# A change to a kernel

A Trainium2 kernel in raw Bass. Each change is traced through the code before it is run; then its result is given, and at the end why.

## The inputs

From the reference program:

~~~python
kernel_name = 'mk_perceiver_d2_seqx_r8_e2c65c'
~~~

The reference program's inputs, by name, type and shape:

~~~text
x: float32 [4, 128, 128]
ctx_1024: float32 [4, 2048, 128]
L0_xattn_Wq: float32 [128, 128]
L0_xattn_bq: float32 [128]
L0_xattn_Wk: float32 [128, 128]
L0_xattn_bk: float32 [128]
L0_xattn_Wv: float32 [128, 128]
L0_xattn_bv: float32 [128]
L0_xattn_Wo: float32 [128, 128]
L0_xattn_bo: float32 [128]
L0_attn_W_in: float32 [128, 512]
L0_attn_conv_w: float32 [256, 1, 4]
L0_attn_conv_b: float32 [256]
L0_attn_W_x: float32 [256, 40]
L0_attn_W_dt: float32 [8, 256]
L0_attn_b_dt: float32 [256]
L0_attn_A_log: float32 [256, 16]
L0_attn_D: float32 [256]
L0_attn_W_out: float32 [256, 128]
L0_ffn_w_gate: float32 [512, 128]
L0_ffn_w_up: float32 [512, 128]
L0_ffn_w_down: float32 [128, 512]
L1_xattn_Wg: float32 [128, 128]
L1_xattn_bg: float32 [128]
L1_xattn_Wo: float32 [128, 128]
L1_xattn_bo: float32 [128]
L1_attn_w_qkv: float32 [384, 128]
L1_attn_w_proj: float32 [128, 128]
L1_attn_b_proj: float32 [128]
L1_attn_rel_bias_table: float32 [32, 16]
L1_ffn_W1: float32 [512, 128]
L1_ffn_b1: float32 [512]
L1_ffn_W2: float32 [128, 512]
L1_ffn_b2: float32 [128]
~~~

## The kernel

This version passes the check below. Parts that the changes do not touch are left out, as marked.

~~~python
from contextlib import ExitStack
import concourse.bass as bass
from concourse import mybir
ALU = mybir.AluOpType
ACT = mybir.ActivationFunctionType
F32 = mybir.dt.float32
BF16 = mybir.dt.bfloat16
AX = mybir.AxisListType.X
P = 128
NB = 4
D = 128
T = NB * P
NH, HD = 16, 8
HG = 4
# ... lines 15 to 17 left out
DH = 2
NS = 16
DTR = 8
CONV = 4
INNER = 512
IC = INNER // P
NDA = 4
NBUCKET = 32
EPS = 1e-5
REGION = 15104
HIGHEST = 3.4e38
ROUND = 12582912.0
INV255 = 1.0 / 255.0
INV127 = 1.0 / 127.0
BC = 2 * NS
DBC = 3 * BC + DTR
EARLY = [("x", T), ("ident", P), ("wqT", D), ("wkT", D), ("wvT", D)]
COLS = [("bq", 1), ("bk", 1), ("bv", 1), ("head_mask", HG), ("conv_b", DH), ("b_dt", DH), ("d_skip", DH),
        ("a_log", DH * NS), ("b1", IC), ("bg", 1), ("one_hot", BC), ("woT", D), ("head_rows", D)]
LATE = [("w_in", 4 * P), ("w_x", DH * DBC), ("w_dt", DH * P), ("w_out", DH * D), ("w_gateT", INNER),
        ("w_upT", INNER), ("w_downT", INNER), ("w1T", INNER), ("w2T", INNER), ("wgT", D), ("wo1", D),
        ("wqkvT", 3 * D), ("w_projT", D), ("bias_table", NH), ("bias_hot", 2 * P)]
ROWS = ["bo0", "bo1", "b_proj", "b2"]
LAG = 2
INVERSE, INVERSE_T, VALUES, SCALE, PROJECT, ADD, RSTD, NORM, TURN = 6, 7, 8, 9, 10, 11, 11, 12, 13
def due(t, stage):
# ... lines 44 to 50 stand in the diff
FILLS = {"early_in": 20, "bc_parts": 16, "hidden": 12, "hidden_rest": 12, "swiglu_out": 4}
SSM_GROUPS = [(0, 2, [(0, 0), (0, 2 * P)], (1, 0)), (2, 3, [(2, 0), (2, P)], (2, 2 * P)),
              (3, 4, [(3, 0), (5, 0)], (4, 0))]
def places(fields):
    at, out = 0, {}
    for name, width in fields:
        out[name] = (at, at + width)
        at += width
    return out, at
def two_layers(nc, early, cols, late, rows, ctx_T, taps, ctx, out):
    st = ExitStack()
    with st:
        def sb(name, shape, dt=F32):
            return st.enter_context(nc.sbuf_tensor(name, shape, dt))
        def sem(name):
            return st.enter_context(nc.semaphore(name))
        ea, n_early = places(EARLY)
        co, n_cols = places(COLS)
        la, n_late = places(LATE)
        early_sb = sb("early_sb", [P, n_early])
        cols_sb = sb("cols_sb", [P, n_cols])
        late_sb = sb("late_sb", [P, n_late])
        rows_sb = sb("rows_sb", [P, len(ROWS), D])
        def E(name):
            return early_sb[:, ea[name][0]:ea[name][1]]
        def C(name, i=0, n=1):
            return cols_sb[:, co[name][0] + i:co[name][0] + i + n]
        def L(name):
            return late_sb[:, la[name][0]:la[name][1]]
        def row(name):
            return rows_sb[:, ROWS.index(name), :]
        ident = E("ident")
        ctx_T_sb = sb("ctx_T_sb", [P, NB, NC, P])
        ctx_sb = sb("ctx_sb", [P, NB, NC, D])
# ... lines 85 to 90 stand in the diff
        stats = sb("stats", [P, NB, 6])
        mv = sb("mv", [P, NB, 2])
        lnv = sb("lnv", [P, NB])
        rstd = sb("rstd", [P, NB])
        xn = sb("xn", [P, NB, D])
        xn_T = sb("xn_T", [P, T])
        ones = sb("ones", [P, P])
        eps_col = sb("eps_col", [P, 1])
        round_col = sb("round_col", [P, 1])
        ident_b = sb("ident_b", [P, P], BF16)
        one_hot_b = sb("one_hot_b", [P, BC], BF16)
        v_T = sb("v_T", [P, P])
        k_groups = sb("k_groups", [P, NG, T])
        v_heads = sb("v_heads", [P, NB, HG, NG, HG, HD])
        neg_max = sb("neg_max", [P, 4, HG])
        probs = sb("probs", [P, 4, HG, P])
        row_sum = sb("row_sum", [P, 2, NH])
# ... lines 108 to 111 left out
        region = sb("region", [P, REGION])
# ... lines 113 to 128 left out
        decay = turn("ssm", [NDA, T])
        wz = turn("heads", [2, HG, NG, HG, HD], at=used["ssm"])
        u = turn("ssm", [DH, T])
        gate = turn("ssm", [DH, T])
        bc_parts = sb("bc_parts", [3 * BC, T], BF16)
        delta = turn("ssm", [DH, T])
        du = turn("ssm", [DH, T])
        a_neg = sb("a_neg", [P, DH, NS])
# ... lines 137 to 139 left out
        used["ssm"] = loop_at + 4 * T
        sp = turn("ssm", [DH, 3, T])
        bc_rest = turn("ssm", [T])
        dt_low = turn("ssm", [T])
        state = turn("ssm", [3, T], at=loop_at)
        c_sb = turn("ssm", [2, T])
        read = turn("ssm", [3, T])
        skip = turn("skip", [DH, P], at=loop_at + 12 * T)
        y2 = turn("ssm", [DH, T])
        du_T = turn("ssm", [NB, DH, P])
        du_B = turn("ssm", [NB, DH, P])
        b_tok = sb("b_tok", [P, NB, NS])
# ... lines 152 to 155 left out
        q_heads = turn("heads", [HG, T], at=8960)
# ... lines 157 to 164 left out
        q_mul = sb("q_mul", [P, NB])
        q_gate = sb("q_gate", [P, NB])
        q_up = sb("q_up", [P, NB])
        q_rnd = turn("swiglu", [NB, D])
        xq = sb("xq", [P, NB, D], BF16)
        xq_T = sb("xq_T", [P, T], BF16)
# ... lines 171 to 175 left out
        h_mul = sb("h_mul", [P, NB])
        h_out = sb("h_out", [P, NB])
        h_rnd = turn("swiglu", [NB, INNER])
# ... lines 179 to 190 left out
        p2_T = turn("gated", [4, 4, P])
        mix_T = turn("gated", [2, P])
        g_T = turn("gated", [T])
        rel_bias = turn("gated", [NH, P])
        ext = sb("ext", [P, 2, 2, IC])
        ext_row = sb("ext_row", [2 * IC, 2])
        ident_255 = sb("ident_255", [2 * IC, 2 * IC])
        neg_round = sb("neg_round", [P, 1])
        rng = sb("rng", [P, 2, 2])
        zs = sb("zs", [P, 2, 8])
        t1 = turn("mlp", [T])
        t2 = turn("mlp", [T])
        h_T = turn("mlp", [IC, T])
        h_r1 = turn("mlp", [IC, T])
        h_r2 = turn("mlp", [IC, T])
        h_q = turn("mlp", [IC, T], BF16)
# ... lines 207 to 212 stand in the diff
            return n - sum(m < n for m in BY_PE)
        def late_proj(b):
            return bank[b - 2][:, 0:P]
        def sums_bank(v):
            return bank[2 if v == 2 * NB - 1 else 7]
        def turned_xn(n, b):
            at = bank[[7 - b % 2 * 4, 6 if b else 7, 5 + b % 2, 7 if b == 3 else b][n]]
            return at[:, 3 * P:4 * P] if n == 1 else at[:, b * P:b * P + P]
        def turned_xq(b):
            return bank[0 if b % 2 else 7][:, 0:P // 2].bitcast(BF16)
        def kv_bank(v, i):
            return bank[4 if v == 0 and i == 1 else 6]
        def v_tok_at(v):
            return bank[6 if v else 4][:, 2 * P:3 * P]
        names = """taps_in early_in cols_in late_in rows_in bias_out bias_in stored consts ones_set eps_set act_step dve_step
            pool_step w_red w_diag w_all w_scaled w_quant bias_vec bias_sb ln_mv ln_rstd xn xnT xnT_sb x_ready
# ... lines 229 to 240 stand in the diff
        block = st.enter_context(nc.Block())
        @block.sync
        def _(sp_):
            sp_.dma_start(early_sb[:, :], early).then_inc(S["early_in"], 16)
            for half, here in ((slice(0, NC // 2), ctx_T_in[0]), (slice(NC // 2, NC), ctx_T_rest_in)):
                sp_.dma_start(ctx_T_sb[:, 0, half, :], ctx_T[0][:, half, :]).then_inc(here, 16)
            sp_.dma_start(cols_sb[:, :], cols).then_inc(S["cols_in"], 16)
            for b in range(1, NB):
                sp_.dma_start(ctx_T_sb[:, b, :, :], ctx_T[b]).then_inc(ctx_T_in[b], 16)
            sp_.dma_start(rows_sb[:, :, :].rearrange("p r d -> p (r d)"),
                          rows.partition_broadcast(P)).then_inc(S["rows_in"], 16)
            sp_.dma_start(late_sb[:, :], late).then_inc(S["late_in"], 16)
# ... lines 253 to 260 stand in the diff
            sp_.wait_ge(S["x_ready"], 3 * NB)
            by_query = bass.AP(bias_dram, P - 1, [[REL + 1, P], [P * (REL + 2), NH], [1, P]])
            sp_.dma_start(rel_bias[:, :, :], by_query).then_inc(S["bias_in"], 16)
            for b in (0, 2):
                sp_.wait_ge(S["x_ready"], 5 * NB + b + 1)
                sp_.dma_start(out[b], X[6][:, b, :]).then_inc(S["stored"], 16)
            sp_.wait_ge(S["stored"], 16 * NB)
        @block.gpsimd
        def _(pool):
            steps = [0]
            def link(ins):
                done(ins, "pool_step")
                steps[0] += 1
                pool.wait_ge(S["pool_step"], steps[0])
            done(pool.memset(ones[:, :], 1.0), "ones_set")
            link(pool.memset(wz[:, :, :, :, :, :].rearrange("p i j g k d -> p (i j g k d)"), 0.0))
            done(pool.memset(v_heads[:, :, :, :, :, :].rearrange("p b j g k d -> p (b j g k d)"), 0.0), "pads")
            done(pool.memset(xn_pad[:, :, 0:CONV - 1], 0.0), "pads")
            done(pool.memset(decay[:, :, 0:T:P], 0.0), "pads")
# ... lines 280 to 284 left out
            def add_bias(i, name):
# ... lines 286 to 290 left out
                done(pool.tensor_tensor(xb[:, :, :], X[i], row(name)[:, None, :].to_broadcast([P, NB, D]), ALU.add),
# ... lines 292 to 295 left out
            for j in range(CONV):
                done(pool.tensor_tensor(w_tap[:, j, :], L("w_in")[:, 0:DH * P], w_tap[:, j, :], ALU.mult), "w_tap")
            pool.wait_ge(S["w_scaled"], 1)
            def quantise_weight(i):
                top_q = 1.0 if i < 3 else 127.0
                if i:
                    pool.wait_ge(S["w_quant"], i)
                link(pool.tensor_scalar(w_tmp[:, :], L(w_names[i]), w_inv[:, i:i + 1], ROUND, ALU.mult, ALU.add))
                link(pool.tensor_scalar(w_tmp[:, :], w_tmp[:, :], ROUND + top_q, ROUND - top_q, ALU.min, ALU.max))
                done(pool.tensor_scalar(wq[i][:, :], w_tmp[:, :], -ROUND, 1.0, ALU.add, ALU.mult), "w_quant")
            for i in range(3):
                quantise_weight(i)
            pool.wait_ge(S["dt_base"], 1)
            pool.wait_ge(S["sp_exp"], DH)
            done(pool.tensor_tensor(delta[:, 1, :], du[:, 1, :], sp[:, 1, 1, :], ALU.add), "delta_rest")
            pool.wait_ge(S["delta_rest"], 1)
            pool.wait_ge(S["u"], DH * len(SSM_GROUPS))
            done(pool.tensor_tensor(du[:, 1, :], delta[:, 1, :], u[:, 1, :], ALU.mult), "du_rest")
# ... lines 314 to 323 stand in the diff
            add_bias(4, "b_proj")
            add_bias(5, "b2")
        @block.scalar
        def _(act):
            steps = [0]
            def link(ins):
                done(ins, "act_step")
                steps[0] += 1
                act.wait_ge(S["act_step"], steps[0])
            def rsqrt_var(i, b):
                act.wait_ge(S["ln_mv"], NB * i + b + 1)
                link(act.activation(lnv[:, b:b + 1], mv[:, b, 1:2], ACT.Ln, bias=eps_col[:, :]))
                done(act.activation(rstd[:, b:b + 1], lnv[:, b:b + 1], ACT.Exp, scale=-0.5), "ln_rstd")
            def copy_xn_T(n, b):
                act.wait_ge(S["xnT"], NB * n + b + 1)
                dst = xn_pad[:, b, CONV - 1:] if n == 1 else xn_T[:, b * P:b * P + P]
                if n == 1:
                    act.wait_ge(S["pads"], 2)
                done(act.activation(dst, turned_xn(n, b), ACT.Copy), "xnT_sb")
# ... lines 343 to 371 left out
            def heads_out(v):
# ... lines 373 to 375 left out
                done(act.activation(o_T[:, :], bank[5][:, 0:P], ACT.Copy), "o_sb")
            def self_keys(b):
                act.wait_ge(S["kv_ps"], 2 * NB + 1 + b // (NB - 1))
                for g in range(NG):
                    rows = slice(32 * g, 32 * g + 32)
                    ins = act.activation(k_groups[rows, g, b * P:b * P + P], bank[6][rows, b * P:b * P + P], ACT.Copy)
                done(ins, "k_sb")
            def attention(ph):
                for t in range(STEPS[ph]):
                    if ph == 0 and t % NG == 3 and t // NG + 1 < NB:
                        keys(t // NG + 1)
                    if t < 4 * NB:
# ... lines 388 to 395 left out
                        for j in range(HG):
                            h = HG * g + j
                            ins = act.activation(probs[:, w % 4, j, :], src[:, j, :], ACT.Exp,
                                                 bias=neg_max[:, w % 4, j:j + 1], scale=1.0 if ph == 0 else -1.0,
                                                 accum_out=row_sum[:, v % 2, h:h + 1])
                        done(ins, "probs")
# ... lines 402 to 413 left out
                    if ph == 1 and t in (1, 4, LAST_QK + 1):
                        self_keys((1, 4, LAST_QK + 1).index(t) + 1)
# ... lines 416 to 430 left out
            done(act.activation(one_hot_b[:, :], C("one_hot", 0, BC), ACT.Copy), "consts")
            done(act.activation(ident_b[:, :], ident, ACT.Copy), "consts")
            done(act.activation(ident_255[:, :], ident[0:2 * IC, 0:2 * IC], ACT.Copy, scale=INV255), "consts")
            a_rates = a_neg[:, :, :].rearrange("p a n -> p (a n)")
            link(act.activation(a_rates, C("a_log", 0, DH * NS), ACT.Exp))
            done(act.activation(a_rates, a_rates, ACT.Copy, scale=-1.0), "a_neg")
# ... lines 437 to 439 left out
            gates(0)
            gates(1)
            channel_inputs(2)
            gates(2)
            for hf in range(DH):
                done(act.activation(skip[:, hf, :], ident, ACT.Copy, scale=C("d_skip", hf)), "skip")
            act.wait_ge(S["dbc_ps"], 1)
            done(act.activation(dt_low[96:96 + DTR, :], bank[6][96:96 + DTR, :], ACT.Copy), "dt_sb")
            done(act.activation(bc_parts[:, :], bank[6][0:3 * BC, :], ACT.Copy), "bc_hi")
            act.preload_act_table_set("natural_log_exp_and_others")
            for hf in range(DH):
                act.wait_ge(S["dt_ps"], hf + 1)
                done(act.activation(sp[:, hf, 0, :], bank[4 + hf][:, :], ACT.Abs, bias=C("b_dt", hf)), "sp_abs")
            for hf in range(DH):
                act.wait_ge(S["sp_abs"], hf + 1)
                link(act.activation(sp[:, hf, 2, :], sp[:, hf, 0, :], ACT.Exp, scale=-1.0))
# ... lines 456 to 483 stand in the diff
                if k >= NDA:
                    act.wait_ge(S["state"], k - NDA + 1)
                dst = decay[:, k % NDA, :].rearrange("p (b t) -> p b t", b=NB)[:, :, 1:]
                src = delta[:, hf, :].rearrange("p (b t) -> p b t", b=NB)[:, :, 1:]
# ... lines 488 to 500 stand in the diff
            for b in range(NB):
                act.wait_ge(S["q_mul"], b // 2 + 1)
                done(act.activation(q_rnd[:, b, :], xn[:, b, :], ACT.Identity, scale=q_mul[:, b:b + 1],
                                    bias=round_col[:, :]), "q_rnd")
            def copy_xq_T(b):
                act.wait_ge(S["xqT"], b + 1)
                done(act.activation(xq_T[:, b * P:b * P + P], turned_xq(b), ACT.Copy), "xqT_sb")
            def silu(b):
                act.wait_ge(S["q_gate"], 1)
                act.wait_ge(S["gate_ps"], b + 1)
                done(act.activation(sw[:, b, :], bank[1 + b % 2][:, :], ACT.Silu, scale=q_gate[:, b:b + 1]), "silu")
            def round_hidden(b):
                act.wait_ge(S["h_mul"], b // 2 + 1)
                done(act.activation(h_rnd[:, b, :], hid[:, b, :], ACT.Identity, scale=h_mul[:, b:b + 1],
                                    bias=round_col[:, :]), "h_rnd")
            def copy_hq_T(b):
                act.wait_ge(S["hqT"], b + 1)
                done(act.activation(hq_T[:, b].rearrange("p c t -> p (c t)"),
                                    bank[5 + b % 2][:, 0:256].bitcast(BF16), ACT.Copy), "hqT_sb")
            copy_xq_T(0)
            copy_xq_T(1)
            silu(0)
            silu(1)
            copy_xq_T(2)
            copy_xq_T(3)
            silu(2)
            silu(3)
# ... lines 528 to 536 left out
            def copy_g(b):
                act.wait_ge(S["g_ps"], b + 1)
                done(act.activation(g_T[:, b * P:b * P + P], bank[4 + b % 2][:, b * P:b * P + P], ACT.Copy),
# ... lines 540 to 552 left out
            def copy_mix(b):
# ... lines 554 to 556 left out
                done(act.activation(mix_T[:, b % 2, :], bank[6][:, (b % 2) * P:(b % 2) * P + P], ACT.Copy), "mix_sb")
# ... lines 558 to 579 left out
            for b in (2, 3):
                act.wait_ge(S["xn"], 5 * NB + b + 1)
                done(act.activation(X[5][:, b, :], late_proj(b), ACT.Copy), "x_ready")
            act.wait_ge(S["z_out"], 1)
            for c in range(IC):
                act.wait_ge(S["hid_ps"], c + 1)
                done(act.activation(h_T[:, c, :], bank[c][:, :], ACT.Gelu, scale=zs[:, 0, 5:6],
                                    bias=C("b1", c)), "hid_sb")
            act.wait_ge(S["z_inv"], 2)
            for c in range(IC - 1):
                done(act.activation(h_r1[:, c, :], h_T[:, c, :], ACT.Identity, scale=zs[:, 1, 1:2], bias=round_col[:, :]),
# ... lines 591 to 597 left out
        def _(dve):
# ... lines 599 to 614 left out
            def normed(i, b):
                dve.wait_ge(S["ln_rstd"], NB * i + b + 1)
                done(dve.tensor_scalar(xn[:, b, :], X[i][:, b, :], mv[:, b, 0:1], rstd[:, b:b + 1],
                                       ALU.subtract, ALU.mult), "xn")
# ... lines 619 to 630 left out
            def weight_sums():
# ... lines 632 to 634 left out
                link(dve.tensor_scalar(w_scale[:, 0:3], bank[6][:, 0:3], 1.0 / (INNER * D), 1e-5, ALU.mult, ALU.max))
                done(dve.tensor_scalar(w_diag[:, :], ident[0:2, 0:2], w_pair[:, 0:1], None, ALU.mult), "w_diag")
            def weight_inverses():
                dve.wait_ge(S["w_all"], 1)
                link(dve.tensor_scalar(w_scale[:, 3:5], bank[6][:, 8:10], INV127, 1e-8, ALU.mult, ALU.max))
                done(dve.reciprocal(w_inv[:, :], w_scale[:, :]), "w_scaled")
            def queries(ph, b):
# ... lines 642 to 644 left out
                for j in range(HG):
                    if ph == 0:
                        ins = dve.tensor_scalar(q_heads[:, j, cols], bank[5][:, cols], C("bq"), C("head_mask", j),
                                                ALU.add, ALU.mult)
                    else:
                        ins = dve.tensor_scalar(q_heads[:, j, cols], bank[5][:, cols], C("head_mask", j), None,
                                                ALU.mult)
# ... lines 652 to 658 left out
            def scaled(v):
# ... lines 660 to 663 left out
                done(dve.tensor_tensor(attn_T[:, v % 2, :], o_T[:, :], sums_bank(v)[:, P:2 * P], ALU.mult), "attn")
            def inverse(v):
                dve.wait_ge(S["probs"], 4 * v + 4)
# ... lines 667 to 678 left out
            def attention(ph):
                i_out = 1 if ph == 0 else 5
                for t in range(STEPS[ph]):
                    if t < 4 * NB:
# ... lines 683 to 689 left out
                        if ph == 0:
                            if w >= 4:
                                dve.wait_ge(S["probs"], w - 3)
                            done(dve.tensor_reduce(neg_max[:, w % 4, :], src, AX, ALU.max, negate=True), "neg_max")
                        else:
                            dve.wait_ge(S["bias_in"], 16)
                            dve.wait_ge(S["probs"], w - 2)
# ... lines 697 to 702 left out
                    if t in query_steps:
                        queries(ph, query_steps.index(t) + 1)
# ... lines 705 to 748 left out
            def affine_bounds(i, w):
                z = zs[:, i, :]
                at = mark(dve.tensor_scalar(z[:, 7:8], rng[:, i, 1:2], z[:, 1:2], 255.0, ALU.mult, ALU.mult))
                done(dve.tensor_tensor(z[:, 5:6], z[:, 0:1], w_scale[:, w:w + 1], ALU.mult), "z_out")
                after(at)
                link(dve.tensor_scalar(z[:, 2:3], z[:, 7:8], ROUND, ROUND, ALU.add, ALU.max))
                link(dve.tensor_scalar(z[:, 6:7], z[:, 2:3], ROUND + 255.0, -1.0, ALU.min, ALU.mult))
# ... lines 756 to 773 left out
            for rest, end in ((bank[6], 2 * BC), (bc_rest, BC)):
                link(dve.tensor_tensor(bc_rest[0:end, :], rest[0:end, :], bc_parts[0:end, :], ALU.subtract))
                done(dve.tensor_copy(bc_parts[0:end, :], bc_rest[0:end, :]), "bc_parts")
                dve.wait_ge(S["bc_parts"], 1 if end > BC else 2)
# ... lines 778 to 786 left out
            done(dve.tensor_tensor(du[:, 0, :], delta[:, 0, :], u[:, 0, :], ALU.mult), "du")
            def drive(k):
                n, hf = k // DH, k % DH
                dve.wait_ge(S["b_ps"], spreads_before(n) + 1)
                if k >= 3:
                    dve.wait_ge(S["state"], k - 2)
                if k == 2:
                    dve.wait_ge(S["b_tok"], 1)
                done(dve.tensor_tensor(bank[3 + k % 3][:, :], du[:, hf, :], bank[spread_bank(n)][:, :], ALU.mult), "drive")
            dve.wait_ge(S["du"], 1)
            drive(0)
            for k in range(NS * DH):
                if k == 1:
                    drive(2)
                    dve.wait_ge(S["du_rest"], 1)
                    drive(1)
                if k >= 2 and k + 1 < NS * DH and (k + 1) // DH not in BY_PE:
                    drive(k + 1)
                if k // DH in BY_PE:
                    dve.wait_ge(S["drive_pe"], DH * BY_PE.index(k // DH) + k % DH + 1)
                else:
                    dve.wait_ge(S["drive"], 3 if k == 1 else drives_before(k) + 1)
                dve.wait_ge(S["decay"], k + 1)
                if k >= 3:
                    dve.wait_ge(S["read"], k - 2)
                done(dve.tensor_tensor_scan(state[:, k % 3, :], decay[:, k % NDA, :], bank[3 + k % 3][:, :], 0.0,
# ... lines 813 to 821 stand in the diff
                dve.wait_ge(S["y"], DH * (NS - 1) + hf + 1)
                done(dve.tensor_tensor(y2[:, hf, :], bank[6 + hf][:, :], gate[:, hf, :], ALU.mult), "y2")
            for b in range(NB):
                dve.wait_ge(S["out_ps"], b + 1)
                done(dve.tensor_tensor(X[2][:, b, :], bank[b][:, 0:P], X[1][:, b, :], ALU.add), "x_ready")
                moments(2, b)
            def token_steps(src, size, step, inv, mul, pair, ready, between=()):
                cols = slice(2 * pair, 2 * pair + 2)
                between = list(between) + [None] * 3
                at = mark(dve.tensor_reduce(size[:, cols], src[:, cols, :], AX, ALU.max, apply_absolute_value=True))
                if between[0]:
                    between[0]()
                after(at)
                at = mark(dve.tensor_scalar(step[:, cols], size[:, cols], 1e-5, None, ALU.max))
                if between[1]:
                    between[1]()
# ... lines 838 to 842 left out
                done(dve.tensor_scalar(mul[:, cols], inv[:, cols], 127.0, None, ALU.mult), ready)
# ... lines 844 to 846 left out
            token_steps(xn, q_abs, q_step, q_inv, q_mul, 0, "q_mul",
                        [lambda: normed(2, 2), lambda: normed(2, 3)])
            dve.wait_ge(S["xn"], 3 * NB)
            token_steps(xn, q_abs, q_step, q_inv, q_mul, 1, "q_mul")
            dve.wait_ge(S["w_scaled"], 1)
            done(dve.tensor_scalar(q_gate[:, :], q_step[:, :], w_scale[:, 0:1], INV127, ALU.mult, ALU.mult), "q_gate")
            link(dve.tensor_scalar(q_up[:, :], q_step[:, :], w_scale[:, 1:2], INV127, ALU.mult, ALU.mult))
            for b in range(NB):
                dve.wait_ge(S["q_rnd"], b + 1)
                done(dve.tensor_scalar(xq[:, b, :], q_rnd[:, b, :], -ROUND, None, ALU.add), "xq")
            def hidden(b):
                dve.wait_ge(S["silu"], b + 1)
                dve.wait_ge(S["up_ps"], b + 1)
                done(dve.scalar_tensor_tensor(hid[:, b, :], bank[3 + b % 2][:, :], q_up[:, b:b + 1], sw[:, b, :],
                                              ALU.mult, ALU.mult), "hid")
            def rounded(b):
                dve.wait_ge(S["h_rnd"], b + 1)
                done(dve.tensor_scalar(hq[:, b, :], h_rnd[:, b, :], -ROUND, None, ALU.add), "hq")
# ... lines 865 to 867 left out
            token_steps(hid, h_abs, h_step, h_inv, h_mul, 0, "h_mul", [lambda: hidden(2)])
            hidden(3)
            dve.wait_ge(S["hid"], NB)
            token_steps(hid, h_abs, h_step, h_inv, h_mul, 1, "h_mul", [lambda: rounded(0), lambda: rounded(1)])
            link(dve.tensor_scalar(h_out[:, :], h_step[:, :], w_scale[:, 2:3], INV127, ALU.mult, ALU.mult))
            rounded(2)
            rounded(3)
            for b in range(NB):
                dve.wait_ge(S["down"], b + 1)
                done(dve.scalar_tensor_tensor(X[3][:, b, :], bank[7 if b % 2 else 0][:, 0:D], h_out[:, b:b + 1],
                                              X[2][:, b, :], ALU.mult, ALU.add), "x_ready")
# ... lines 879 to 890 left out
            def finish_gated(b):
# ... lines 892 to 896 left out
                done(dve.scalar_tensor_tensor(X[4][:, b, :], bank[7][:, 128 + (b % 2) * P:256 + (b % 2) * P],
                                              inv[:, b:b + 1], xb[:, b, :], ALU.mult, ALU.add), "x_ready")
# ... lines 899 to 929 left out
            def late_normed(b):
                dve.wait_ge(S["ln_rstd"], 5 * NB + b + 1)
                done(dve.tensor_scalar(xn[:, b, :], late_proj(b), mv[:, b, 0:1], rstd[:, b:b + 1],
                                       ALU.subtract, ALU.mult), "xn")
# ... lines 934 to 950 left out
            rounded_at = mark(dve.tensor_scalar(t1, bank[6][:, :], zs[:, 0, 1:2], ROUND, ALU.mult, ALU.add))
# ... lines 952 to 962 left out
            last = IC - 1
            rounded_at = mark(dve.tensor_scalar(h_r1[:, last, :], h_T[:, last, :], zs[:, 1, 1:2], ROUND,
                                                ALU.mult, ALU.add))
            affine_bounds(1, 4)
            def clip(c):
                if c == last:
# ... lines 969 to 972 left out
                return done(ins, "h_clip") if c == last else mark(ins)
# ... lines 974 to 976 left out
            clip(last)
# ... lines 978 to 984 left out
            for b in range(NB):
                dve.wait_ge(S["down8"], b + 1)
                done(dve.scalar_tensor_tensor(X[6][:, b, :], bank[3 + b][:, 0:D], zs[:, 1, 5:6], xb[:, b, :],
                                              ALU.mult, ALU.add), "x_ready")
        @block.tensor
        def _(pe):
            def mm(dst, lhsT, rhs, start=True, stop=True):
                return pe.matmul(dst, lhsT, rhs, start=start, stop=stop)
            def turn_xn(i, n, b):
# ... lines 994 to 1006 left out
                done(pe.transpose(turned_xn(n, b), xn[:, b, :], ident), "xnT")
            def keep_warm(n, at):
                for _ in range(n):
                    mm(bank[at][:, 0:2 * P], ones[:, :].bitcast(BF16)[:, 0:P], ones[:, :].bitcast(BF16))
            def keys_values(v, i):
# ... lines 1012 to 1015 left out
                for j in range(HG):
                    pe.wait_ge(ctx_T_rest_in if v == 0 and j >= HG // 2 else ctx_T_in[v], 16)
                    for g in range(NG):
                        ins = mm(kv_bank(v, i)[32 * g:32 * g + 32, i * P:i * P + P],
# ... lines 1020 to 1022 left out
            def turn_values(v):
                pe.wait_ge(S["k_sb"], v + 1)
                pe.wait_ge(S["vT_sb"], v + 1)
                done(pe.transpose(v_tok_at(v), v_T[:, :], ident), "v_tok_ps")
            def weight_sums():
# ... lines 1028 to 1031 left out
                mm(bank[6][:, 0:3], ones[:, :], w_red[:, 0:3])
                pe.transpose(bank[6][0:2, P:2 * P], w_red[:, 3:5], ident)
                done(mm(bank[6][0:NH, 2 * P:4 * P], L("bias_table")[0:NBUCKET, :], L("bias_hot")[0:NBUCKET, :]), "bias_vec")
            def spread_maxima():
                pe.wait_ge(S["w_diag"], 1)
                done(mm(bank[6][:, 8:10], ones[0:2, :], w_diag[:, :]), "w_all")
            def channels(i, part):
# ... lines 1039 to 1041 left out
                if part == "gates":
                    for hf in range(DH):
                        ins = mm(bank[gate_bank][:, at + hf * n:at + hf * n + n],
# ... lines 1045 to 1048 left out
                conv_bank, col = conv_at[part]
                for j in range(CONV):
                    ins = mm(bank[conv_bank][:, col:col + n], w_tap[:, j, part * P:part * P + P],
                             xn_pad[:, b0:b1, j:j + P], j == 0, j == CONV - 1)
                done(ins, "conv_ps")
            def self_queries_keys(b0, b1):
# ... lines 1055 to 1059 left out
                done(mm(bank[5][:, cols], L("wqkvT")[:, 0:D], xn_T[:, cols]), "q_ps")
                done(mm(bank[6][:, cols], L("wqkvT")[:, D:2 * D], xn_T[:, cols]), "kv_ps")
            def self_values():
                pe.wait_ge(S["xnT_sb"], 4 * NB)
                for b in range(NB):
                    ins = mm(bank[7][:, b * P:b * P + P], xn_T[:, b * P:b * P + P], L("wqkvT")[:, 2 * D:3 * D])
                done(ins, "v_ps")
            def turn_probs(w):
                pe.wait_ge(S["probs"], w + 1)
# ... lines 1069 to 1072 left out
                for j in range(HG):
                    ins = pe.transpose(bank[3 + w % 2][:, j * P:j * P + P], probs[:, w % 4, j, :], ident)
                done(ins, "probs_T_ps")
            def turn_inverse(ph, b):
# ... lines 1077 to 1086 left out
                done(pe.transpose(sums_bank(v)[0:NH, 0:P], inv_sum[:, v % 2, :], ident), "invT_ps")
            def heads(ph, b):
# ... lines 1089 to 1096 left out
                for j in range(HG):
                    for g in range(NG):
                        ins = mm(bank[5][32 * g:32 * g + 32, 0:P],
# ... lines 1100 to 1102 left out
            def spread_inverse(ph, b):
                v = ph * NB + b
                pe.wait_ge(S["invT_sb"], v + 1)
                done(mm(sums_bank(v)[:, P:2 * P], C("head_rows", 0, D)[0:NH, :], inv_T[:, :]), "spread_ps")
            def attention(ph):
                w_o = C("woT", 0, D) if ph == 0 else L("w_projT")
                for t in range(STEPS[ph]):
                    if t < 4 * NB:
# ... lines 1111 to 1116 left out
                        if t >= 3:
                            pe.wait_ge(S["probs" if ph == 0 else "neg_max"], ph * 16 + t - 2)
                        for j in range(HG):
                            ins = mm(bank[t % 3][:, j * P:j * P + P],
# ... lines 1121 to 1127 left out
                    if ph == 0 and t == 1:
                        pe.wait_ge(S["xnT_sb"], NB)
                        done(mm(bank[5][:, P:T], E("wqT"), xn_T[:, P:T]), "q_ps")
# ... lines 1131 to 1145 left out
                    if ph == 0:
                        for group, part in CHANNELS.get(t, ()):
                            channels(group, part)
# ... lines 1149 to 1154 left out
                    if due(t, PROJECT) is not None:
                        v = ph * NB + due(t, PROJECT)
                        pe.wait_ge(S["attn"], v + 1)
                        done(mm(bank[5][:, 2 * P:3 * P], attn_T[:, v % 2, :], w_o), "proj")
# ... lines 1159 to 1169 left out
            done(mm(bank[5][:, 0:P], E("wqT"), xn_T[:, 0:P]), "q_ps")
            keys_values(0, 0)
            attention(0)
            for part in (0, 1, "gates"):
                channels(2, part)
            for i, (b0, b1, _, _) in enumerate(SSM_GROUPS):
                cols = slice(b0 * P, b1 * P)
                for hf in range(DH):
                    pe.wait_ge(S["u"], DH * i + hf + 1)
                    ins = mm(bank[6][0:DBC, cols], L("w_x")[:, hf * DBC:(hf + 1) * DBC], u[:, hf, cols],
                             hf == 0, hf == DH - 1)
            done(ins, "dbc_ps")
            pe.wait_ge(S["dt_sb"], 1)
            for hf in range(DH):
                done(mm(bank[4 + hf][:, :], L("w_dt")[96:96 + DTR, hf * P:hf * P + P], dt_low[96:96 + DTR, :]), "dt_ps")
            keep_warm(FILLS["bc_parts"], 7)
# ... lines 1186 to 1201 stand in the diff
                        bc_parts[:, :]), "c_ps")
            def tokens_of_b():
                pe.wait_ge(S["dt_base"], 1)
                for b in range(NB):
                    for hf in range(DH):
                        ins = mm(bank[5][:, b * NS:b * NS + NS], u[:, hf, b * P:b * P + P],
                                 L("w_x")[:, hf * DBC:hf * DBC + NS], hf == 0, hf == DH - 1)
                done(ins, "b_tok_ps")
            def turn_du(hf):
                if hf:
                    pe.wait_ge(S["duT_sb"], hf)
                else:
                    pe.wait_ge(S["drive"], 2 * DH)
                for b in range(NB):
                    ins = pe.transpose(bank[1][:, b * P:b * P + P], du[:, hf, b * P:b * P + P], ident)
# ... lines 1217 to 1226 stand in the diff
            spread_b(1)
# ... lines 1228 to 1233 stand in the diff
                n, hf = k // DH, k % DH
                if k in (2, 4):
                    turn_du(k // 2 - 1)
                if hf == 0 and n + 2 < NS and n != 1:
                    spread_b(n + 2)
                    spread_c(n + 2)
                elif k == 3:
                    spread_b(3)
                    spread_c(3)
                if (k + 3) // DH in BY_PE:
                    drive(k + 3)
                if k == NS * DH - 1:
                    pe.wait_ge(S["read_last"], 1)
                else:
                    pe.wait_ge(S["read"], k + 1)
                done(mm(bank[6 + hf][:, :], ident, read[:, k % 3, :], False, n == NS - 1), "y")
            for hf in range(DH):
                pe.wait_ge(S["y2"], hf + 1)
                for b in range(NB):
                    ins = mm(bank[b][:, 0:P], y2[:, hf, b * P:b * P + P],
                             L("w_out")[:, hf * D:hf * D + D], hf == 0, hf == DH - 1)
                    if hf == DH - 1:
                        done(ins, "out_ps")
            def turn_xq(b):
                pe.wait_ge(S["xq"], b + 1)
                if b >= 2:
                    pe.wait_ge(S["xqT_sb"], b - 1)
                done(pe.transpose(turned_xq(b), xq[:, b, :], ident_b[:, :]), "xqT")
            def gate_up(b):
                pe.wait_ge(S["w_quant"], 2)
                pe.wait_ge(S["xqT_sb"], b + 1)
                if b >= 2:
                    pe.wait_ge(S["silu"], b - 1)
                done(mm(bank[1 + b % 2][:, :], xq_T[:, b * P:b * P + P], wq[0][:, :]), "gate_ps")
                if b >= 2:
                    pe.wait_ge(S["hid"], b - 1)
                done(mm(bank[3 + b % 2][:, :], xq_T[:, b * P:b * P + P], wq[1][:, :]), "up_ps")
# ... lines 1271 to 1278 left out
            def down(b):
# ... lines 1280 to 1283 left out
                for c in range(IC):
                    ins = mm(bank[7 if b % 2 else 0][:, 0:D], hq_T[:, b, c, :], wq[2][:, c * P:c * P + P],
# ... lines 1286 to 1306 left out
            def gated_queries(b):
# ... lines 1308 to 1310 left out
                done(mm(bank[4 + b % 2][:, b * P:b * P + P], L("wgT"), xn_T[:, b * P:b * P + P]), "g_ps")
            def gated_scores(b, g):
                if b >= 1:
                    pe.wait_ge(S["p2"], 4 * (b - 1) + g + 1)
                done(mm(bank[g][:, :], g_T[:, b * P:b * P + P],
                        ctx_T_sb[:, b, 4 * g:4 * g + 4, :].rearrange("p c k -> p (c k)")), "g_scores")
            def mix(b, g):
# ... lines 1318 to 1322 left out
                for c in range(4):
                    ins = mm(bank[6][:, (b % 2) * P:(b % 2) * P + P], ctx_sb[:, b, HG * c + g, :], p2_T[:, w % 4, c, :],
                             g == 0 and c == 0, g == 3 and c == 3)
                done(ins, "mix")
            def project_mix(b):
# ... lines 1328 to 1332 left out
                done(mm(bank[7][:, 128 + (b % 2) * P:256 + (b % 2) * P], mix_T[:, b % 2, :], L("wo1")), "fin")
# ... lines 1334 to 1343 left out
            for b in range(NB):
                ins = mm(bank[7][:, b:b + 1], xn_T[:, b * P:b * P + P], C("bg"))
# ... lines 1346 to 1349 left out
            for b in range(NB):
                for g in range(4):
# ... lines 1352 to 1355 left out
                    for c in range(4):
                        ins = pe.transpose(bank[4 + w % 2][:, c * P:c * P + P], p2[:, b % 2, g, c * P:c * P + P], ident)
# ... lines 1358 to 1371 left out
            def late_project(b):
# ... lines 1373 to 1375 left out
                mm(late_proj(b), ident, xb[:, b, :], True, False)
                pe.wait_ge(S["attn"], v + 1)
                done(mm(late_proj(b), attn_T[:, v % 2, :], L("w_projT"), False, True), "proj")
            def turn_last_xn(b):
                pe.wait_ge(S["xn"], 5 * NB + b + 1)
                ins = pe.transpose(bank[6][:, b * P:b * P + P], xn[:, b, :], ident)
                if b == NB - 1:
                    done(ins, "xnT_all")
            def extremes(i):
                pe.wait_ge(S["ext"], NB + i)
                done(pe.transpose(bank[7][0:2 * IC, 384:512], ext[:, i, :, :].rearrange("p m c -> p (m c)"), ident),
                     "ext_ps")
                pe.wait_ge(S["ext_row"], i + 1)
                done(mm(bank[7][:, 256:256 + 2 * IC], ext_row[:, i:i + 1].to_broadcast([2 * IC, P]), ident_255[:, :]),
# ... lines 1390 to 1406 left out
            for c in range(IC):
                done(mm(bank[c][:, :], wq[3][:, c * P:c * P + P], xq_T[:, :]), "hid_ps")
            extremes(1)
            for i, c in enumerate((0, 1, IC - 1, 2)):
# ... lines 1411 to 1414 left out
                for b in range(NB):
                    ins = mm(bank[3 + b][:, 0:D], h_q[:, c, b * P:b * P + P], wq[4][:, c * P:c * P + P],
# ... lines 1417 to 1431 left out
def packed(inputs):
# ... lines 1433 to 1440 left out
    def col(v):
        return v.reshape(-1, P).T
    head_mask = np.zeros((P, HG), np.float32)
    one_hot = np.zeros((P, BC), np.float32)
    for p in range(P):
        head_mask[p, p // HD % HG] = HD ** -0.5
        if p < 3 * BC:
            one_hot[p, p % BC] = 1.0
# ... lines 1449 to 1453 left out
    early = {"x": a["x"].transpose(1, 0, 2).reshape(P, T), "ident": np.eye(P, dtype=np.float32),
             "wqT": a["L0_xattn_Wq"].T, "wkT": a["L0_xattn_Wk"].T, "wvT": a["L0_xattn_Wv"].T}
    cols = {"bq": col(a["L0_xattn_bq"]), "bk": col(a["L0_xattn_bk"]), "bv": col(a["L0_xattn_bv"]), "head_mask": head_mask,
# ... lines 1457 to 1459 left out
            "woT": a["L0_xattn_Wo"].T, "head_rows": head_rows}
    late = {"w_in": a["L0_attn_W_in"], "w_x": by_chunk(w_x), "w_dt": rows_of(a["L0_attn_W_dt"], 96),
            "w_out": by_chunk(a["L0_attn_W_out"]), "w_gateT": a["L0_ffn_w_gate"].T, "w_upT": a["L0_ffn_w_up"].T,
            "w_downT": by_chunk(a["L0_ffn_w_down"].T), "w1T": a["L1_ffn_W1"].T, "w2T": by_chunk(a["L1_ffn_W2"].T),
            "wgT": a["L1_xattn_Wg"].T, "wo1": a["L1_xattn_Wo"], "wqkvT": a["L1_attn_w_qkv"].T,
            "w_projT": a["L1_attn_w_proj"].T, "bias_table": rows_of(a["L1_attn_rel_bias_table"]), "bias_hot": buckets()}
    rows = [a[n] for n in ("L0_xattn_bo", "L1_xattn_bo", "L1_attn_b_proj", "L1_ffn_b2")]
    context = a["ctx_1024"]
    return {
# ... lines 1469 to 1473 left out
        "taps": np.ascontiguousarray(a["L0_attn_conv_w"].reshape(DH * P, CONV).T.reshape(-1)),
        "ctx": np.ascontiguousarray(context),
    }
def kernel(**inputs):
# ... lines 1478 to 1481 left out
    args = [nc.dram_tensor(n, a.shape, mybir.dt.from_np(a.dtype), kind="ExternalInput").ap() for n, a in arrays.items()]
    out = nc.dram_tensor("out", (NB, P, D), F32, kind="ExternalOutput").ap()
# ... lines 1484 to 1486 left out
~~~

## The check

Each version is built for the chip and then run in the instruction-level simulator with its race detector on. The run must end, and the outputs must be finite and agree with the reference within bounds. A version can fail by a data race, a semaphore race, a deadlock, NaN or inf, wrong values, a read of memory that it has not written, or a refusal by the build. The simulator fills memory that was never written with NaN and refuses most reads of bytes that still belong to an earlier tile.

## Change 1, to the kernel above

~~~diff
--- before.py
+++ after.py
@@ -44,7 +44,8 @@
     b = (t - stage) // NG
     return b if (t - stage) % NG == 0 and 0 <= b < NB else None
 STEPS = NG * (NB - 1) + TURN + 1, 4 * NB
-BY_PE = tuple(range(5, NS, 2))
+BY_PE = tuple(n for n in range(5, NS) if n % 4)
+C_ROWS = 3
 WEIGHTS = 9
 LAST_TURN, LAST_QK = 2, 6
 CHANNELS = {17: [(0, 0)], 18: [(0, 1)], 23: [(0, "gates"), (1, "gates")], 25: [(1, 0), (1, 1)]}
@@ -85,6 +86,7 @@
         bias_vec = sb("bias_vec", [NH, 2 * P])
         REL = 2 * P - 1
         bias_dram = nc.dram_tensor("bias_scratch", (NH, P * (REL + 2)), F32)
+        c_dram = nc.dram_tensor("c_scratch", (NS, T), F32)
         X = [E("x").rearrange("p (b d) -> p b d", b=NB)]
         X += [sb(f"x{i}", [P, NB, D])[:, :, :] for i in range(1, 7)]
         xb = sb("xb", [P, NB, D])
@@ -207,6 +209,14 @@
         bank = [st.enter_context(nc.psum_tensor(f"bank{i}", [P, 512], F32)) for i in range(8)]
         def spread_bank(n):
             return 1 if n == 1 else 0
+        def c_at(n):
+            return c_sb[:, n % 4, :] if n % 4 < 2 else probs[:, n % 4 - 2].rearrange("p h k -> p (h k)")
+        def du_B_at(n, b):
+            if BY_PE.index(n) % 2:
+                return probs[:, 2 + b // 2, 2 * (b % 2):2 * (b % 2) + DH, :]
+            return du_B[:, b]
+        def c_rows_until(n):
+            return 16 * ((n - C_ROWS) // 4 + 1)
         def drives_before(k):
             return k - DH * sum(n < k // DH for n in BY_PE)
         def spreads_before(n):
@@ -229,12 +239,13 @@
             xb_ready q_ps q_heads wz kv_ps k_first k_sb vT_sb v_tok_ps v_ps v_sb scores neg_max probs probs_T_ps
             probs_T_sb pv inv_sum invT_ps invT_sb spread_ps o_sb attn proj gates_ps conv_ps w_tap u gate_sb dbc_ps
             bc_hi bc_parts dt_sb dt_ps sp_abs sp_exp dt_base delta delta_rest du du_rest read_last skip a_neg pads k_pads b_ps c_ps c_sb
-            decay drive drive_pe b_tok_ps b_tok duT duT_sb du_B state read y y2 out_ps q_mul q_rnd h_mul h_rnd xq q_gate xqT xqT_sb gate_ps up_ps silu
+            decay drive drive_pe b_tok_ps b_tok duT duT_sb du_B c_rows c_out state read y y2 out_ps q_mul q_rnd h_mul h_rnd xq q_gate xqT xqT_sb gate_ps up_ps silu
             hid hq hqT hqT_sb down g_ps g_sb g_scores c_gate_ps c_gate row_max shift p2 p2T p2T_sb mix mix_sb
             fin ext ext_ps ext_row rng z_inv z_out xnT_all xq8 hid_ps hid_sb h_round h_clip h_q h_q_last down8""".split()
         S = {n: sem("s_" + n) for n in names}
         ctx_T_in = [sem(f"s_ctx_T_in{b}") for b in range(NB)]
         ctx_T_rest_in = sem("s_ctx_T_rest_in")
+        c_in = [sem(f"s_c_in{i}") for i in range(4)]
         ctx_in = [sem(f"s_ctx_in{b}") for b in range(NB)]
         def done(ins, name):
             return ins.then_inc(S[name], 1)
@@ -253,8 +264,15 @@
             sp_.dma_start(w_tap[:, :, :].rearrange("p j c -> p (j c)"), taps.partition_broadcast(P)).then_inc(S["taps_in"], 16)
             for b in range(NB):
                 sp_.dma_start(ctx_sb[:, b, :, :], ctx[b].rearrange("(p r) d -> p r d", r=NC)).then_inc(ctx_in[b], 16)
+            sp_.wait_ge(S["c_rows"], 1)
+            sp_.dma_start(c_dram[:, :], bc_rest[2 * BC + NS:3 * BC, :]).then_inc(S["c_out"], 16)
+            sp_.wait_ge(S["c_out"], 16)
+            for n in range(C_ROWS, NS):
+                if n >= 4:
+                    sp_.wait_ge(S["read"], DH * (n - 3))
+                every = bass.AP(c_dram, n * T, [[0, P], [1, T]])
+                sp_.dma_start(c_at(n), every).then_inc(c_in[n % 4], 16)
             sp_.wait_ge(S["bias_sb"], 1)
-            sp_.wait_ge(S["state"], 2)
             skewed = bass.AP(bias_dram, 0, [[P * (REL + 2), NH], [REL + 2, P], [1, REL]])
             sp_.dma_start(skewed, bias_vec[:, None, 0:REL].to_broadcast([NH, P, REL])).then_inc(S["bias_out"], 16)
             sp_.wait_ge(S["bias_out"], 16)
@@ -314,10 +332,13 @@
             for k in range(NS * DH - 1):
                 n = k // DH
                 pool.wait_ge(S["state"], k + 1)
-                pool.wait_ge(S["c_sb"], n + 1)
+                if n < C_ROWS:
+                    pool.wait_ge(S["c_sb"], n + 1)
+                else:
+                    pool.wait_ge(c_in[n % 4], c_rows_until(n))
                 if k >= 3:
                     pool.wait_ge(S["y"], k - 2)
-                done(pool.tensor_tensor(read[:, k % 3, :], state[:, k % 3, :], c_sb[:, n % 2, :], ALU.mult), "read")
+                done(pool.tensor_tensor(read[:, k % 3, :], state[:, k % 3, :], c_at(n), ALU.mult), "read")
             for i in (3, 4):
                 quantise_weight(i)
             add_bias(3, "bo1")
@@ -456,28 +477,25 @@
                 done(act.activation(sp[:, hf, 1, :], sp[:, hf, 2, :], ACT.Ln, bias=1.0), "sp_exp")
             def copy_c(n):
                 act.wait_ge(S["c_ps"], n + 1)
-                if n >= 2:
-                    act.wait_ge(S["read"], DH * (n - 1))
-                done(act.activation(c_sb[:, n % 2, :], bank[2][:, :], ACT.Copy), "c_sb")
+                done(act.activation(c_at(n), bank[2][:, :], ACT.Copy), "c_sb")
             def copy_du_T(hf):
                 act.wait_ge(S["duT"], hf + 1)
                 done(act.activation(du_T[:, :, hf, :], bank[1][:, :].rearrange("p (b c) -> p b c", b=NB), ACT.Copy),
                      "duT_sb")
-            def scale_du(n):
+            def scale_du(n, part):
                 i = BY_PE.index(n)
-                if i:
-                    act.wait_ge(S["drive_pe"], DH * i)
+                if i >= 2:
+                    act.wait_ge(S["drive_pe"], DH * (i - 1))
                 else:
                     act.wait_ge(S["b_tok"], 1)
                     act.wait_ge(S["duT_sb"], DH)
-                for b in range(NB):
-                    ins = act.activation(du_B[:, b].rearrange("p h c -> p (h c)"), du_T[:, b].rearrange("p h c -> p (h c)"),
-                                         ACT.Copy, scale=b_tok[:, b, n:n + 1])
+                for b in (2 * part, 2 * part + 1):
+                    ins = act.activation(du_B_at(n, b), du_T[:, b], ACT.Copy, scale=b_tok[:, b, n:n + 1])
                 done(ins, "du_B")
             act.wait_ge(S["a_neg"], 1)
             for k in range(NS * DH):
                 n, hf = k // DH, k % DH
-                if hf == 0 and n:
+                if hf == 0 and 0 < n < C_ROWS:
                     copy_c(n)
                 if n == 0:
                     act.wait_ge(S["delta_rest" if hf else "delta"], 1)
@@ -488,13 +506,14 @@
                 done(act.activation(dst, src, ACT.Exp, scale=a_neg[:, hf, n:n + 1]), "decay")
                 if k == 0:
                     copy_c(0)
+                    done(act.activation(bc_rest[2 * BC:3 * BC, :], bank[6][2 * BC:3 * BC, :], ACT.Copy), "c_rows")
                     act.wait_ge(S["b_tok_ps"], 1)
                     done(act.activation(b_tok[:, :, :].rearrange("p b n -> p (b n)"), bank[5][:, 0:NB * NS], ACT.Copy),
                          "b_tok")
                 if k in (5, 6):
                     copy_du_T(k - 5)
-                if hf == DH - 1 and n + 1 in BY_PE:
-                    scale_du(n + 1)
+                if n + 1 in BY_PE:
+                    scale_du(n + 1, hf)
             for b in range(NB):
                 rsqrt_var(2, b)
             act.preload_act_table_set("silu_and_others")
@@ -813,9 +832,9 @@
                                             ALU.mult, ALU.add), "state")
             last = NS * DH - 1
             dve.wait_ge(S["state"], last + 1)
-            dve.wait_ge(S["c_sb"], NS)
+            dve.wait_ge(c_in[(NS - 1) % 4], c_rows_until(NS - 1))
             dve.wait_ge(S["y"], last - 2)
-            done(dve.tensor_tensor(read[:, last % 3, :], state[:, last % 3, :], c_sb[:, (NS - 1) % 2, :], ALU.mult),
+            done(dve.tensor_tensor(read[:, last % 3, :], state[:, last % 3, :], c_at(NS - 1), ALU.mult),
                  "read_last")
             dve.wait_ge(S["gate_sb"], len(SSM_GROUPS))
             for hf in range(DH):
@@ -1186,16 +1205,19 @@
             pe.wait_ge(S["bc_parts"], 2)
             pe.wait_ge(S["consts"], 2)
             def spread_b(n):
+                if n in BY_PE:
+                    return
                 if n == 2:
                     pe.wait_ge(S["drive"], DH + 1)
                 elif n > 2:
                     pe.wait_ge(S["drive"], drives_before(DH * n))
                 else:
                     pe.wait_ge(S["gate_sb"], len(SSM_GROUPS))
-                if n not in BY_PE:
-                    done(mm(bank[spread_bank(n)][:, :], one_hot_b[0:3 * BC, n:n + 1].to_broadcast([3 * BC, P]),
-                            bc_parts[:, :]), "b_ps")
+                done(mm(bank[spread_bank(n)][:, :], one_hot_b[0:3 * BC, n:n + 1].to_broadcast([3 * BC, P]),
+                        bc_parts[:, :]), "b_ps")
             def spread_c(n):
+                if n >= C_ROWS:
+                    return
                 if n >= 1:
                     pe.wait_ge(S["c_sb"], n)
                 done(mm(bank[2][:, :], one_hot_b[0:3 * BC, NS + n:NS + n + 1].to_broadcast([3 * BC, P]),
@@ -1217,10 +1239,10 @@
                 done(ins, "duT")
             def drive(k):
                 n, hf = k // DH, k % DH
-                pe.wait_ge(S["du_B"], BY_PE.index(n) + 1)
+                pe.wait_ge(S["du_B"], 2 * BY_PE.index(n) + 2)
                 pe.wait_ge(S["state"], k - 2)
                 for b in range(NB):
-                    ins = pe.transpose(bank[3 + k % 3][:, b * P:b * P + P], du_B[:, b, hf, :], ident)
+                    ins = pe.transpose(bank[3 + k % 3][:, b * P:b * P + P], du_B_at(n, b)[:, hf, :], ident)
                 done(ins, "drive_pe")
             spread_b(0)
             spread_c(0)
@@ -1228,6 +1250,7 @@
             tokens_of_b()
             spread_c(1)
             pe.wait_ge(S["skip"], DH)
+            pe.wait_ge(S["c_rows"], 1)
             for hf in range(DH):
                 mm(bank[6 + hf][:, :], skip[:, hf, :], u[:, hf, :], True, False)
             for k in range(NS * DH):
~~~

### Trace

1. The hunks, in order.
   - `BY_PE` becomes 5,6,7,9,10,11,13,14,15; `C_ROWS = 3` is new.
   - `c_dram` (16 x 512 fp32 in DRAM) is new.
   - `c_at`, `du_B_at` and `c_rows_until` put C slots in `c_sb[0..1]` and `probs[0..1]`, and a second du_B in `probs[2..3]`.
   - Semaphores `c_rows`, `c_out` and four `c_in` are new.
   - The sync queue stores C rows, reloads them broadcast, and loses `wait_ge(S["state"], 2)`.
   - Pool reads `c_at(n)`, waiting on `c_sb` or `c_in`.
   - ACT: `copy_c` loses its read wait, `scale_du` is split in two, and a copy of bank 6 rows 64:96 to `bc_rest` is added.
   - DVE: the last read waits on `c_in[3]`.
   - PE: `spread_b` and `spread_c` return early, `drive` waits for `2*idx+2`, and a `c_rows` wait precedes the skip matmuls.

2. C rows: do partitions 80..95 hold C in full fp32? `one_hot[p, p % BC] = 1.0` for p < 96 and the three-part bf16 split require three copies of the 32 B/C rows in bank 6. The split's first `bc_parts` copy takes rows 0:96, and its remainders use only rows 0:64. The old C spread used column `NS + n`, so in the third copy C row n sits at 64+16+n = 80+n. The store `bc_rest[2 * BC + NS:3 * BC, :]` is rows 80..95, 16 rows, matching `c_dram`. ACT writes rows 64..95 first, and `c_rows` gates the store. The values are fp32, no less precise than the split.

3. Does the ACT read of bank 6 meet another engine? DVE reads bank 6 rows 0:64 for the split. PE waits `bc_parts` 2 before `spread_c(0)`, and ACT's `copy_c(0)` waits `c_ps` 1 before the new copy, so DVE is finished. The next PE writer of bank 6 is the skip matmul, behind `pe.wait_ge(S["c_rows"], 1)`. ACT's copy needs nothing issued after that wait, so no cycle arises. The Trainium skill's PSUM page treats simultaneous access to one bank and quadrant by two engines as an error; these two waits prevent it.

4. Is `bc_rest` overlaid? From the printed turns, `sp` spans loop_at+4T..10T, `bc_rest` 10T..11T, `dt_low` 11T..12T. `state` restarts at loop_at with 3T, so `c_sb` would span 3T..5T and `read` 5T..8T; `skip` starts at 12T and the rest follow it. The body of `turn` is left out, but this placement follows from the printed `at` arguments. Nothing printed in the scan overlays `bc_rest` before `c_out` is met.

5. DMA slots by hand.
   - n=3: `probs[1]`, no read wait, `c_in[3]`, Pool waits 16.
   - n=4: `c_sb[0]`, waits read 2 (reads k=0,1 of n=0 done).
   - n=5: waits 4, `c_sb[1]`. n=6: waits 6, `probs[0]`, whose n=2 reads were k=4,5.
   - n=7: waits 8, `probs[1]`, and Pool waits 32.
   - n=14: `c_in[2]` has had 6,10,14, giving 48; the formula gives 16*(11//4+1)=48.
   - n=15: `c_in[3]` has had 3,7,11,15, giving 64; the formula gives 64. n=12 gives 48 likewise.

6. Can two DMAs on one `c_in` be in flight together? The DMA skill page warns that intermediate counts of two such transfers mix. DMA n issues only after the reads of n-4 finished, and those reads waited for the full count of DMA n-4. So only one is outstanding per semaphore. The store is awaited through `c_out` 16 before any reload, which covers the DRAM read after write.

7. Is `probs` still being read from attention phase 0? PE transposes it there. Every ACT write to it here follows ACT's wait on `dbc_ps`, issued by PE after `attention(0)`; the PSUM page says matmuls start and complete in program order. The DMA for n=3 follows `c_rows`, itself after that wait. Phase 1 writes come after the scan outputs pass through `y`, `y2` and X[2]. Slots 0,1 (C) and 2,3 (du_B) do not overlap.

8. `copy_c` without its read wait: only n=0,1,2 are copied, into `c_sb[0]`, `c_sb[1]`, `probs[0]`, three distinct slots. `spread_c` n=1,2 still waits `c_sb` n before reusing bank 2. PE k=0 calls `spread_c(2)` and waits for `copy_c(1)` at ACT k=2; that needs c_ps 2, already issued. No block.

9. `scale_du` counts. For n=5, parts run at ACT k=8 and 9, so `du_B` reaches 2; PE `drive(10)` at k=7 waits 2. Index 1 (n=6) uses `probs`, needing no earlier drive. Index 2 (n=7) waits `drive_pe` 2, both drives of n=5, the last user of that buffer. Index 8 (n=15) waits 14, through index 6. Each wait covers the buffer two indices back.

10. Could ACT and PE block each other? PE `drive(k+3)` at even k+3 needs ACT through decay k+2, which waits state k-1; `drive` itself waits state k+1, needing decay k. Before n=11, ACT k=20 waits `drive_pe` 8, drives 18 and 19, issued by PE at 15 and 16; `drive(19)` needs state 17, decay 16 and DVE `drive(16)`. All precede. The last, `drive(31)` at PE k=28, needs du_B 18 from ACT k=29, which needs state 26. Scan 25 needs read 23, whose y count is 20, already issued. The chain moves.

11. DVE drives are now k=0..9, 16, 17, 24, 25. `spreads_before(8)+1` = 6, and the spreads 0,1,2,3,4,8 make 6; n=12 gives 7. `spread_b(8)` at PE k=12 waits drive 10, which includes k=9, the last reader of bank 0. `spread_b(12)` waits 12, after k=16,17. DVE scan 16 waits 11, the eleventh drive. Dropping the waits for PE-made n is not felt: `drive(k)` waits state k-2, so the scan that read bank 3+k%3 is over.

12. The removed sync wait on `state` 2: the bias DMA now follows reloads gated on read 24, which is later. `bias_sb` still guards its source, and its consumer is phase 1. Nothing in the scan waits for it.

13. Operands: the ACT copies are [P,2,128] on both sides with a [P,1] scale, Pool multiplies SBUF operands only, and the DMAs touch SBUF and DRAM only. `read_last` waits `c_in[3]` 64, which covers n=15.

14. The riskiest access is the DMA broadcast into a C slot still being read; `sp_.wait_ge(S["read"], DH * (n - 3))` closes it. No fault was found, so a pass is expected, with some doubt left in the omitted `turn` lines.

Verdict before the run: it passes the check (chance of passing: 87 in 100).

### Result

The version failed with a data race.

~~~text
RaceCondition: Single-core race (core 0)
WRITE(region) without proper synchronization with prior op READ(region) that updates s_c_out to 16, but this WRITE only waited on s_c_out >= 0. The prior op is SDMA packets on HWDGE queue of SP (qSPDynamicHW) engines 0,1,2,3,4,5,6,7,8,9,10,11,12,13,14,15 (#14 on engine 0).
Prior Instruction I-67 :  SP DMACopy wait:S[s_c_rows]>=1 out=[dt.float32@c_scratch_set:[[512, 16], [1, 512]]] in=[dt.float32@region_set+1219584:[[15104, 16], [1, 512]]] queue=qSPDynamicHW mode=Copy oob_is_err=True cce_op=AluOpType.bypass single_packet=False ant_dge_precooked=True  update:S[s_c_out]+=16
Current Instruction I-555 : ACT Activation wait:S[s_duT]>=1 out=[dt.float32@region_set+11264:[[15104, 128], [256, 4], [1, 128]]] in=[dt.float32@bank1_set:[[512, 128], [1, 512]], 0, 1, 0] func=ActivationFunctionType.Copy  update:S[s_duT_sb]++1
~~~

## Trying a fix

The message sets ACT's write of `du_T` (I-555, `region` column 11264, waiting only `s_duT`) against the SP store's read of `bc_rest` (I-67), which raises `s_c_out` to 16. The store starts at 1219584 = 80*15104 + 11264, the same column at partition 80. From the printed `turn` calls, likely: `skip` has its own counter, so the "ssm" items after `read` continue at loop_at+8T: `y2` 8T..10T, `du_T` 10T..12T, over `bc_rest` and `dt_low`. The added store reads `bc_rest` into the scan, and only SP waits on `c_out`; ACT reaches `copy_du_T(0)` at k=5 without it. A repair that does not move the buffer must order that write after all 16 increments. The wait belongs in `copy_du_T`, the only printed writer of `du_T`; moving the buffer would need space that the left-out `turn` lines govern.

~~~diff
--- before.py
+++ after.py
@@ -480,4 +480,5 @@
                 done(act.activation(c_at(n), bank[2][:, :], ACT.Copy), "c_sb")
             def copy_du_T(hf):
+                act.wait_ge(S["c_out"], 16)
                 act.wait_ge(S["duT"], hf + 1)
                 done(act.activation(du_T[:, :, hf, :], bank[1][:, :].rearrange("p (b c) -> p b c", b=NB), ACT.Copy),
~~~

The full count of `c_out` means that the store has finished reading `bc_rest` before ACT overwrites it, and later writers of those bytes follow ACT. No cycle arises: the store needs only `c_rows`, which ACT raises at k=0, and nothing after k=5. `c_out` has a single DMA, so 16 is exact. The remaining risk is a second overlay or buffer race among the new `probs` slots that this stop hid; the printed waits appear to cover them. Chance of passing: 87 in 100.

The patched version passed the check.

The pass confirms that the wait closes the reported race and that no further fault showed in the simulator; the patched version was not run on a chip. The patch cures the fault: both `copy_du_T` writes follow the whole store. It gives up only the overlap of those copies, and of ACT's work behind them, with an unfinished store. A wait in the `if k in (5, 6):` branch would serve equally. The body of `turn` is left out, so the placement was an inference, marked likely; the two column offsets in the message, both 11264, show the overlay without it.

## Why change 1 failed

The Trainium skill's DMA page gives the rule: only the full completion count shows that a DMA has finished. Before the change, the printed reader of `bc_rest` was DVE's split, which PE's `pe.wait_ge(S["bc_parts"], 2)` put before any `duT`; the new store has no such order. A chip could store wrong C rows if the store is late. How late the store runs on a chip was not measured.

The trace in hindsight. Step 4 went wrong. It said "`skip` starts at 12T and the rest follow it", and concluded that nothing printed in the scan overlays `bc_rest`. The call is `turn("skip", [DH, P], at=loop_at + 12 * T)`: it uses the key "skip", while `y2` and `du_T` use "ssm", whose cursor goes on from `read`. Adding up the printed shapes under that key would have shown the overlay.

Step 14 then named the wrong riskiest access and left its doubt on the omitted lines.

`copy_du_T` also stands in the passing kernel, so the write looked settled. Step 3 used the `bc_parts` ordering for bank 6, and step 4 took `c_out` as the end of the new DMA read, but no step looked for a wait on `c_out` before the `copy_du_T` writes.

To carry over. When a change gives an overlaid buffer a new DMA reader, work out the columns of every later buffer in the same memory, whatever its cursor key or `at`. For each that overlaps, find the order, direct or through another engine, that puts its writes after that DMA's read, such as a wait on that DMA's full completion count.
